# FFN weight quantisation divided between GpSimd (scale and round) and VectorE (clip), with separate semaphores for the null-value window and each stage, and rounding undone by adding the negated constant

A Trainium2 kernel in raw Bass, reviewed for correctness before it was run.

## The reference

~~~python
import numpy as np
import jax
import jax.numpy as jnp
def _softmax(x, axis=-1):
    return jax.nn.softmax(x, axis=axis)
def _gelu(x):
    return jax.nn.gelu(x, approximate=True)
def _silu(x):
    return jax.nn.silu(x)
def _sigmoid(x):
    return jax.nn.sigmoid(x)
def _layernorm(x, axis=-1, eps=1e-05):
    m = jnp.mean(x, axis=axis, keepdims=True)
    v = jnp.var(x, axis=axis, keepdims=True)
    return (x - m) / jnp.sqrt(v + eps)
def _scatter_add(tgt, idx, src, axis=0):
    return tgt.at[idx].add(src)
def _segment_sum(src, seg, n):
    return jax.ops.segment_sum(src, seg, n)
kernel_name = 'mk_xattn_ffn_d1_seqx_r8_8ed88a'
def setup_inputs(seed: int=0):
    np.random.seed(seed)
    _w = jnp.asarray
    def _rec_inputs():
        import jax
        import jax.numpy as jnp
        _rk = jax.random.key(seed)
        x = 7.22e-05 + 1 * jax.random.normal(jax.random.fold_in(_rk, 1), (8, 56, 128), jnp.float32)
        _lenS = 56 - jax.random.randint(jax.random.fold_in(_rk, 7), (8,), 0, max(1, 56 // 4) + 1, jnp.int32)
        _lenS2 = 1500 - jax.random.randint(jax.random.fold_in(_rk, 8), (8,), 0, max(1, 1500 // 4) + 1, jnp.int32)
        _ctx_1024P = jax.random.normal(jax.random.fold_in(_rk, 11), (8, 16, 128), jnp.float32)
        _ctx_1024c = jax.random.dirichlet(jax.random.fold_in(_rk, 511), 0.3 * jnp.ones((16,), jnp.float32), (8, 1500))
        _ctx_1024t = jnp.einsum('bsk,bkd->bsd', _ctx_1024c, _ctx_1024P)
        _ctx_1024t = _ctx_1024t * jax.lax.rsqrt(jnp.mean(jnp.square(_ctx_1024t)) + 1e-12) * 0.953939
        ctx_1024 = 4.13588e-05 + 0.999923 * (_ctx_1024t + 0.3 * jax.random.normal(jax.random.fold_in(_rk, 611), (8, 1500, 128), jnp.float32))
        return (x, ctx_1024)
    x, ctx_1024 = _rec_inputs()
    def _L0_xattn_setup():
        import jax, jax.numpy as jnp
        import numpy as np
        DIM = 128
        HEADS = 16
        DIM_HEAD = 64
        SCALE = DIM_HEAD ** (-0.5)
        EPS = 1e-05
        def stable_layernorm(x, g):
            x = x / jax.lax.stop_gradient(jnp.max(x, axis=-1, keepdims=True))
            mean = jnp.mean(x, axis=-1, keepdims=True)
            var = jnp.mean(jnp.square(x - mean), axis=-1, keepdims=True)
            return (x - mean) * jax.lax.rsqrt(var + EPS) * g
        key = jax.random.key(seed)
        ks = jax.random.split(key, 6)
        b, n, m = (4, 256, 256)
        inner = HEADS * DIM_HEAD
        return {'x': jax.random.normal(ks[0], (b, n, DIM), jnp.float32), 'context': jax.random.normal(ks[1], (b, m, DIM), jnp.float32), 'Wq': jax.random.normal(ks[2], (DIM, inner), jnp.float32) * 0.02, 'Wkv': jax.random.normal(ks[3], (DIM, 2 * inner), jnp.float32) * 0.02, 'Wo': jax.random.normal(ks[4], (inner, DIM), jnp.float32) * 0.02, 'g_in': jnp.ones((DIM,), jnp.float32), 'g_out': jnp.ones((DIM,), jnp.float32), 'null_kv': jax.random.normal(ks[5], (2, DIM_HEAD), jnp.float32)}
    _L0_xattn_all = _L0_xattn_setup()
    _L0_xattn_in = {k: v for k, v in _L0_xattn_all.items() if k in ('Wq', 'Wkv', 'Wo', 'g_in', 'g_out', 'null_kv')}
    del _L0_xattn_all
    def _L0_ffn_setup():
        import jax, jax.numpy as jnp
        import numpy as np
        HIDDEN = 128
        INNER = 512
        def _weight_quant(w):
            scale = 1.0 / jnp.clip(jnp.mean(jnp.abs(w)), 1e-05)
            wq = jnp.clip(jnp.round(w * scale), -1.0, 1.0) / scale
            return w + jax.lax.stop_gradient(wq - w)
        def _act_quant(x):
            scale = 127.0 / jnp.clip(jnp.max(jnp.abs(x), axis=-1, keepdims=True), 1e-05)
            xq = jnp.clip(jnp.round(x * scale), -128.0, 127.0) / scale
            return x + jax.lax.stop_gradient(xq - x)
        def _bitlinear(x, w):
            return jnp.einsum('bsi,oi->bso', _act_quant(x), _weight_quant(w))
        key = jax.random.key(seed)
        k0, k1, k2, k3 = jax.random.split(key, 4)
        x = jax.random.normal(k0, (4, 256, HIDDEN), dtype=jnp.float32)
        w_gate = jax.random.normal(k1, (INNER, HIDDEN), dtype=jnp.float32) / np.sqrt(HIDDEN)
        w_up = jax.random.normal(k2, (INNER, HIDDEN), dtype=jnp.float32) / np.sqrt(HIDDEN)
        w_down = jax.random.normal(k3, (HIDDEN, INNER), dtype=jnp.float32) / np.sqrt(INNER)
        return {'x': x, 'w_gate': w_gate, 'w_up': w_up, 'w_down': w_down}
    _L0_ffn_all = _L0_ffn_setup()
    _L0_ffn_in = {k: v for k, v in _L0_ffn_all.items() if k in ('w_gate', 'w_up', 'w_down')}
    del _L0_ffn_all
    return {'x': x, 'ctx_1024': ctx_1024, 'L0_xattn_Wq': _L0_xattn_in['Wq'], 'L0_xattn_Wkv': _L0_xattn_in['Wkv'], 'L0_xattn_Wo': _L0_xattn_in['Wo'], 'L0_xattn_g_in': _L0_xattn_in['g_in'], 'L0_xattn_g_out': _L0_xattn_in['g_out'], 'L0_xattn_null_kv': _L0_xattn_in['null_kv'], 'L0_ffn_w_gate': _L0_ffn_in['w_gate'], 'L0_ffn_w_up': _L0_ffn_in['w_up'], 'L0_ffn_w_down': _L0_ffn_in['w_down']}
def reference(x, ctx_1024, L0_xattn_Wq, L0_xattn_Wkv, L0_xattn_Wo, L0_xattn_g_in, L0_xattn_g_out, L0_xattn_null_kv, L0_ffn_w_gate, L0_ffn_w_up, L0_ffn_w_down):
    import jax
    import jax.numpy as jnp
    def _L0_xattn_ref(x, context, Wq, Wkv, Wo, g_in, g_out, null_kv):
        import jax, jax.numpy as jnp
        import numpy as np
        DIM = 128
        HEADS = 16
        DIM_HEAD = 64
        SCALE = DIM_HEAD ** (-0.5)
        EPS = 1e-05
        def stable_layernorm(x, g):
            x = x / jax.lax.stop_gradient(jnp.max(x, axis=-1, keepdims=True))
            mean = jnp.mean(x, axis=-1, keepdims=True)
            var = jnp.mean(jnp.square(x - mean), axis=-1, keepdims=True)
            return (x - mean) * jax.lax.rsqrt(var + EPS) * g
        b, n, _ = x.shape
        x = stable_layernorm(x, g_in)
        q = x @ Wq
        kv = context @ Wkv
        k, v = jnp.split(kv, 2, axis=-1)
        def to_heads(t):
            return t.reshape(b, t.shape[1], HEADS, DIM_HEAD).transpose(0, 2, 1, 3)
        q, k, v = (to_heads(q), to_heads(k), to_heads(v))
        nk = jnp.broadcast_to(null_kv[0], (b, HEADS, 1, DIM_HEAD))
        nv = jnp.broadcast_to(null_kv[1], (b, HEADS, 1, DIM_HEAD))
        k = jnp.concatenate([nk, k], axis=2)
        v = jnp.concatenate([nv, v], axis=2)
        q = q * SCALE
        sim = jnp.einsum('bhid,bhjd->bhij', q, k)
        attn = jax.nn.softmax(sim.astype(jnp.float32), axis=-1).astype(sim.dtype)
        out = jnp.einsum('bhij,bhjd->bhid', attn, v)
        out = out.transpose(0, 2, 1, 3).reshape(b, n, HEADS * DIM_HEAD)
        out = out @ Wo
        return stable_layernorm(out, g_out)
    def _L0_ffn_ref(x, w_gate, w_up, w_down):
        import jax, jax.numpy as jnp
        import numpy as np
        HIDDEN = 128
        INNER = 512
        def _weight_quant(w):
            scale = 1.0 / jnp.clip(jnp.mean(jnp.abs(w)), 1e-05)
            wq = jnp.clip(jnp.round(w * scale), -1.0, 1.0) / scale
            return w + jax.lax.stop_gradient(wq - w)
        def _act_quant(x):
            scale = 127.0 / jnp.clip(jnp.max(jnp.abs(x), axis=-1, keepdims=True), 1e-05)
            xq = jnp.clip(jnp.round(x * scale), -128.0, 127.0) / scale
            return x + jax.lax.stop_gradient(xq - x)
        def _bitlinear(x, w):
            return jnp.einsum('bsi,oi->bso', _act_quant(x), _weight_quant(w))
        gate = jax.nn.silu(_bitlinear(x, w_gate))
        up = _bitlinear(x, w_up)
        return _bitlinear(gate * up, w_down)
    x = x + _L0_xattn_ref(_layernorm(x, axis=-1), ctx_1024, L0_xattn_Wq, L0_xattn_Wkv, L0_xattn_Wo, L0_xattn_g_in, L0_xattn_g_out, L0_xattn_null_kv)
    x = x + _L0_ffn_ref(_layernorm(x, axis=-1), L0_ffn_w_gate, L0_ffn_w_up, L0_ffn_w_down)
    return x
_drawn_inputs = setup_inputs
def setup_inputs(seed=0):
    import zlib
    import numpy as np
    out = dict(_drawn_inputs(seed))
    spreads = {'L0_xattn_g_in': (1.0, 0.6), 'L0_xattn_g_out': (1.0, 0.2)}
    factors = {'L0_xattn_Wq': 3.82, 'L0_xattn_null_kv': 8.0}
    for name, (base, spread) in spreads.items():
        noise = np.random.default_rng([zlib.crc32(name.encode()), seed]).standard_normal(out[name].shape)
        drawn = base * np.exp(spread * noise) if base else spread * noise
        out[name] = jnp.asarray(drawn.astype(out[name].dtype))
    for name, factor in factors.items():
        out[name] = (out[name] * factor).astype(out[name].dtype)
    return out
~~~

## The kernel before

This version passed the check below.

Parts that the change does not touch are left out, as marked.

~~~python
from contextlib import ExitStack
import concourse.bass as bass
from concourse import mybir
ALU = mybir.AluOpType
ACT = mybir.ActivationFunctionType
AX = mybir.AxisListType
F32 = mybir.dt.float32
F32R = mybir.dt.float32r
BF16 = mybir.dt.bfloat16
P = 128
B, N, D = 8, 56, 128
M = 1500
H, DH = 16, 64
INNER = H * DH
FF = 512
PAIRS = H // 2
QT = P // H
TILES = N // QT
ROWS = TILES * P
CH, CR = 12, 125
BANK, BANKS = 500, 3
CB = CH // BANKS
NB = 2
GROUPS = B // NB
GR = NB * N
SLOTS = NB * TILES
AHEAD = 4
TA, TA_LAST = 3, 4
LATE_C = 8
EPS = 1e-5
ROUND = 1.5 * 2.0 ** 23
SCALE = DH ** -0.5
START = [("copy", "wqT0", ("probsT", 0)), ("copy", "wqT1", ("probsT", 1)),
# ... lines 34 to 41 left out
VECTOR_ORDER = ("xT", "ct0", "ct1", "wnk", "ct2", "qk0", "n0", "qk1", "n1", "qk2", "qk3")
WARM = 12
N_START = len(START)
PREP = [(2, 0, "ct0"), (3, 0, "ct1"), (4, 0, "ct2"), (10, 0, "ct0"), (12, 0, "ct1"), (12, 1, "ct2")]
FOLD = [(8, 0, "qk0"), (8, 1, "qk1"), (9, 0, "qk2"), (9, 1, "qk3")]
FINISH = [(6, 1, "u0"), (7, 0, "u1"), (7, 1, "o"), (10, 1, "xt"), (11, 0, "gate"), (11, 1, "up"),
          (13, 0, "ht"), (13, 1, "down")]
WEIGHTS = [(3, 1, "wsum"), (5, 0, "wgT"), (6, 0, "wuT"), (7, 0, "wdT"), (7, 1, "nvoT"), (10, 1, "nvo")]
PREP_FIRST = [(0, 1, "ct0"), (1, 0, "ct1"), (1, 1, "ct2")] + PREP[3:]
SPLIT = ("qk0", "qk1", "qk2", "qk3", "ct0", "ct1", "ct2")
EARLY = ("ct0", "ct1", "ct2", "qk0", "qk1", "qk2", "qk3", "xt")
HEADS = 4
POOL_OPS = 4
FINISH_OPS = 15
def steps_at(kind, u, place):
# ... lines 57 to 61 left out
    return [n for s, p, n in steps if (s, p) == (u, place)]
def steps_of(kind):
    return [n for u in range(SLOTS) for place in (0, 1) for n in steps_at(kind, u, place)]
N_FIRST, N_MIDDLE = len(steps_of("first")), len(steps_of("middle"))
N_SPLIT = len(PREP) + len(FOLD)
# ... lines 67 to 82 left out
def wait(eng, semaphore, value):
    if isinstance(value, int) and value <= 0:
        return
    eng.wait_ge(semaphore, value)
def row(tensor, index):
    if isinstance(index, int):
        return tensor[0:GR, index, :]
    return tensor[0:GR, bass.ds(index, 1), :].rearrange("p a d -> p (a d)")
def build(nc, x, ctx, Wq, Wkv, Wo, g_in, g_out, null_kv, w_gate, w_up, w_down,
          identity, query_of, half_of, head_window, head_of, out):
    with ExitStack() as stack:
        def sb(name, shape, dt=F32):
            return stack.enter_context(nc.sbuf_tensor(name, shape, dt))
        def psum(name, shape, dt=F32):
            return stack.enter_context(nc.psum_tensor(name, shape, dt))
        def sem(name):
            return stack.enter_context(nc.semaphore(name))
# ... lines 100 to 120 left out
        wo = sb("wo", [P, PAIRS, D])
        ff_gate = sb("ff_gate", [P, FF], BF16)
        ff_up = sb("ff_up", [P, FF], BF16)
        ff_down = sb("ff_down", [P, FF], BF16)
        ff_q = sb("ff_q", [P, FF], BF16)
        work = sb("work", [P, 9 * D])
        uT = work[:, 0:PAIRS * GR].rearrange("p (h n) -> p h n", h=PAIRS)
        x2 = work[:, 0:D]
        hqT = work[:, D:3 * D].bitcast(BF16).rearrange("p (k n) -> p k n", n=P)
        yq = work[:, 3 * D:3 * D + D // 2].bitcast(BF16)
        yqT = work[:, 3 * D + D // 2:4 * D].bitcast(BF16)
        hidden = work[0:GR, 4 * D:8 * D]
        z = work[:, 8 * D:9 * D]
        ident = sb("ident", [P, P])
        ident16 = sb("ident16", [P, P], BF16)
        ones = sb("ones", [P, P])
        sel = sb("sel", [P, QT])
        null_v = sb("null_v", [P, 1])
        null_k = sb("null_k", [P, 1])
        halves = sb("halves", [P, 2])
# ... lines 141 to 151 left out
        xw = attnT[0:GR, INNER:INNER + GROUPS * D].rearrange("p (g d) -> p g d", g=GROUPS)
        window = attnT[:, INNER + GROUPS * D:INNER + GROUPS * D + 240].rearrange("p (a b) -> p a b", b=15)
        raw_ffn = attnT[:, 0:3 * FF]
        wnk = result[:, 0:H]
        head_rows = gout[0:H, :]
# ... lines 157 to 162 left out
        mxs = sb("mxs", [P, GROUPS])
        minus_half = sb("minus_half", [P, GROUPS])
        part_max = sb("part_max", [P, 2, 2])
        neg_max = sb("neg_max", [P, 2])
# ... lines 167 to 169 left out
        wabs = sb("wabs", [P, 3])
        wmean = sb("wmean", [P, 3])
        wscale = sb("wscale", [P, 3])
        f = sb("f", [P, 16])
        x_loaded = sem("x_loaded")
# ... lines 175 to 177 left out
        wq_loaded = sem("wq_loaded")
        late_loaded = sem("late_loaded")
        ctx_loaded = sem("ctx_loaded")
        constants_set = sem("constants_set")
# ... lines 182 to 189 left out
        root_done = sem("root_done")
        side_filled = sem("side_filled")
        side_drained = sem("side_drained")
        side_rounded = sem("side_rounded")
        side_tanh = sem("side_tanh")
        qk_stashed = sem("qk_stashed")
        qk_split = sem("qk_split")
        ctx_split = sem("ctx_split")
        scores_ready = sem("scores_ready")
        maxima_found = sem("maxima_found")
        neg_max_ready = sem("neg_max_ready")
        exp_done = sem("exp_done")
        sum_found = sem("sum_found")
        inv_ready = sem("inv_ready")
        probs_ready = sem("probs_ready")
        late_hi_ready = sem("late_hi_ready")
        late_lo_ready = sem("late_lo_ready")
        probsT_ready = sem("probsT_ready")
        pT_hi_ready = sem("pT_hi_ready")
        pT_lo_ready = sem("pT_lo_ready")
        attn_ready = sem("attn_ready")
        attn_drained = sem("attn_drained")
        finish_step = sem("finish_step")
        weights_summed = sem("weights_summed")
        weights_step = sem("weights_step")
        weights_quantised = sem("weights_quantised")
        rounding_asked = sem("rounding_asked")
        pool_step = sem("pool_step")
        scales_ready = sem("scales_ready")
        null_sel_ready = sem("null_sel_ready")
        rows_quantised = sem("rows_quantised")
        out_written = sem("out_written")
        x_rows = x.rearrange("b n d -> (b n) d")
        out_rows = out.rearrange("b n d -> (b n) d")
        ctx_v = ctx.rearrange("b (p c) d -> b p c d", c=CH)
        attn_by_head = attnT[:].rearrange("p (t e i h) -> p t e i h", e=2, i=QT, h=PAIRS)
        def by_head(a, e):
            return a.rearrange("p (t e i h) -> p e h t i", e=2, i=QT, h=PAIRS)[:, e]
        def bank_of(name):
            kind, k = name
            return {"probsT": probsT[:, 4 * k:4 * k + 4, :].rearrange("p c n -> p (c n)"),
                    "scores": scores[:, min(k, BANKS - 1), :], "attn": attn[:], "side": side[:]}[kind] \
                if kind != "probsT" else probsT[:].rearrange("p (k c) n -> p k (c n)", k=BANKS)[:, k]
        block = stack.enter_context(nc.Block())
        @block.sync
        def _(sp):
# ... lines 236 to 253 left out
            def store(group, kind):
                down = Sides(kind, group + 1).base + \
                    (steps_of(kind).index("down") if kind != "end" else len(FINISH) - 1)
                sp.wait_ge(side_drained, down + 1)
                dst = out_rows[GR * group:GR * group + GR, :] if isinstance(group, int) else \
# ... lines 259 to 262 left out
            sp.wait_ge(start_read, 5)
            sp.dma_start(raw_ffn[:, 0:FF].rearrange("p (b d) -> p b d", d=D),
                         w_gate.rearrange("(b p) d -> p b d", p=P)).then_inc(late_loaded, 16)
            sp.dma_start(raw_ffn[:, FF:2 * FF].rearrange("p (b d) -> p b d", d=D),
                         w_up.rearrange("(b p) d -> p b d", p=P)).then_inc(late_loaded, 16)
            sp.dma_start(raw_ffn[:, 2 * FF:3 * FF], w_down).then_inc(late_loaded, 16)
            for e in range(2):
                sp.dma_start(null_v[e * DH:(e + 1) * DH, :], null_kv[1:2, :].rearrange("a d -> d a")
                             ).then_inc(late_loaded, 16)
            sp.dma_start(window, head_window).then_inc(late_loaded, 16)
            sp.dma_start(gout[0:GR, :], g_out.rearrange("(a d) -> a d", a=1).broadcast_to((GR, D))
                         ).then_inc(late_loaded, 16)
            sp.dma_start(wv[:], Wkv[:, INNER:2 * INNER]).then_inc(late_loaded, 16)
            sp.dma_start(wo[:], Wo.rearrange("(h p) d -> p h d", p=P)).then_inc(late_loaded, 16)
            load(2, side_rounded, 3)
            load(3, side_rounded, N_SPLIT)
# ... lines 279 to 285 left out
        LATE = 16 * 9
        SMALL = 16 * 6
        @block.gpsimd
        def _(pool):
            def root(cols, count):
                pool.wait_ge(root_asked, count)
                pool.tensor_tensor(rstd[0:GR, 0:cols], ve[0:GR, 0:cols], minus_half[0:GR, 0:cols],
                                   ALU.pow).then_inc(root_done, 1)
            def split_low(batch, par):
                pool.wait_ge(ctx_split, 2 * batch + 1)
                pool.tensor_tensor(ctx_lo[0:CR, par, :, :], raw[0:CR, :, :], ctx_hi[0:CR, par, :, :].bitcast(F32),
                                   ALU.subtract).then_inc(ctx_split, 1)
            def split_low_qk(g):
                pool.wait_ge(qk_split, 2 * g + 1)
                pool.tensor_tensor(qk_lo[:, 1, :], qk_next[:], qk_hi[:, 1, :].bitcast(F32), ALU.subtract
                                   ).then_inc(qk_split, 1)
            def normalise(g, u):
# ... lines 303 to 308 left out
                                   ).then_inc(probs_ready, 1)
            def group(kind, g):
                for u in range(SLOTS):
                    j, v = divmod(u, TILES)
                    if kind != "first" and u in (8, 9):
                        root(1, 2 + 2 * (g - 1) + (u - 8) + 1)
                    if kind != "first" and u == 9:
                        round_rows(g - 1)
                    if kind != "first" and u == 12:
                        round_hidden(g - 1)
                    normalise(g, u)
                    if kind != "first" and u == 9:
                        scales(g - 1)
                    if u == 1:
                        split_low_qk(g)
                    if kind == "first" and u == 2:
                        null_window()
                    if kind == "first" and u in (3, 4, 5):
                        quantise_weights(u - 3)
                    if v == TILES - 1 and not (kind == "last" and j == NB - 1):
                        split_low(NB * g + j + 1, (j + 1) % 2)
            def carry():
                pool.tensor_tensor(f[0:GR, 14:15], minus_half[0:GR, 0:1], minus_half[0:GR, 0:1], ALU.mult)
            def null_window():
                pool.wait_ge(late_loaded, LATE)
                pool.tensor_scalar(window, window, null_v[:, 0:1], 1.0, ALU.mult, ALU.mult
                                   ).then_inc(weights_quantised, 1)
            def quantise_weights(k):
                w = raw_ffn[:, k * FF:(k + 1) * FF]
                pool.wait_ge(weights_step, 1)
                if k > 0:
                    pool.wait_ge(side_filled, steps_of("first").index(("wgT", "wuT")[k - 1]) + 1)
                pool.tensor_scalar(w, w, wscale[:, k:k + 1], ROUND, ALU.mult, ALU.add).then_inc(weights_step, 1)
                pool.wait_ge(weights_step, 2 * k + 2)
                pool.tensor_scalar(w, w, ROUND, 1.0, ALU.subtract, ALU.min).then_inc(weights_step, 1)
                pool.wait_ge(weights_step, 2 * k + 3)
                pool.tensor_scalar(ff_q[:], w, -1.0, 1.0, ALU.max, ALU.mult).then_inc(weights_quantised, 1)
            def round_rows(grp):
                pool.wait_ge(rounding_asked, 2 * grp + 1)
                carry()
                pool.tensor_scalar(z[0:GR, :], z[0:GR, :], rstd[0:GR, 0:1], f[0:GR, 3:4], ALU.mult, ALU.mult
                                   ).then_inc(pool_step, 1)
                pool.wait_ge(pool_step, POOL_OPS * grp + 1)
                carry()
                pool.tensor_scalar(z[0:GR, :], z[0:GR, :], ROUND, 1.0, ALU.add, ALU.mult).then_inc(pool_step, 1)
                pool.wait_ge(pool_step, POOL_OPS * grp + 2)
                carry()
                pool.tensor_scalar(yq[0:GR, :], z[0:GR, :], ROUND, 1.0, ALU.subtract, ALU.mult
                                   ).then_inc(rows_quantised, 1)
            def scales(grp):
                pool.tensor_scalar(f[0:GR, 4:5], wmean[0:GR, 0:1], f[0:GR, 7:8], 0.5, ALU.mult, ALU.mult
                                   ).then_inc(pool_step, 1)
                pool.wait_ge(pool_step, POOL_OPS * grp + 3)
                carry()
                pool.tensor_scalar(f[0:GR, 5:6], wmean[0:GR, 1:2], f[0:GR, 7:8], f[0:GR, 4:5],
                                   ALU.mult, ALU.mult).then_inc(scales_ready, 1)
            def round_hidden(grp):
                pool.wait_ge(rounding_asked, 2 * grp + 2)
                carry()
                pool.tensor_scalar(hidden, hidden, f[0:GR, 3:4], ROUND, ALU.mult, ALU.add).then_inc(pool_step, 1)
                pool.wait_ge(pool_step, POOL_OPS * grp + 4)
                carry()
                pool.tensor_scalar(ff_q[0:GR, :], hidden, ROUND, 1.0, ALU.subtract, ALU.mult
                                   ).then_inc(rows_quantised, 1)
            pool.memset(minus_half[:], -0.5).then_inc(constants_set, 1)
            pool.memset(ones[:], 1.0).then_inc(constants_set, 1)
            pool.wait_ge(constants_set, 2)
            root(GROUPS, 1)
            root(GROUPS, 2)
            split_low(0, 0)
            group("first", 0)
            with pool.Fori(1, GROUPS - 1) as g:
                group("middle", g)
            group("last", GROUPS - 1)
            root(1, 2 + 2 * (GROUPS - 1) + 1)
            root(1, 2 + 2 * (GROUPS - 1) + 2)
            round_rows(GROUPS - 1)
            scales(GROUPS - 1)
            round_hidden(GROUPS - 1)
        @block.scalar
        def _(act):
# ... lines 390 to 414 left out
            def side_step(name, sides, g, par):
                n, r = sides.take(name)
                if name in ("o", "wsum", "nvoT", "nvo", "up", "down"):
                    return
                act.wait_ge(side_filled, n + 1)
                if name in ("ct0", "ct1", "ct2"):
                    k = int(name[2])
# ... lines 422 to 433 left out
                elif name == "gate":
                    act.wait_ge(scales_ready, g)
                    nc.scalar.activation(hidden, side[0:GR, :], ACT.Tanh, scale=f[0:GR, 4:5]).then_inc(side_tanh, 1)
                elif name == "ht":
                    nc.scalar.copy(hqT[:, :, 0:GR], side16[:, 0:FF].rearrange("p (k n) -> p k n", n=P)[:, :, 0:GR]
                                   ).then_inc(side_drained, 1)
                elif name in ("wgT", "wuT", "wdT"):
                    dst = {"wgT": ff_gate, "wuT": ff_up, "wdT": ff_down}[name]
                    nc.scalar.copy(dst[:], side16[:, 0:FF]).then_inc(side_drained, 1)
            def sum_weights():
                act.wait_ge(late_loaded, LATE)
                for k, unused in enumerate((work[:, 0:FF], work[:, FF:2 * FF], ff_down[:])):
                    nc.scalar.activation(unused, raw_ffn[:, k * FF:(k + 1) * FF], ACT.Abs,
                                         accum_out=wabs[:, k:k + 1]).then_inc(weights_summed, 1)
            def drain_attn(kind, g, u):
# ... lines 449 to 455 left out
            def group(kind, g):
                sides = Sides(kind, g)
                for u in range(SLOTS):
                    j, v = divmod(u, TILES)
                    for name in steps_at(kind, u, 0):
                        side_step(name, sides, g, (j + 1) % 2)
                    if kind != "first" or u >= 2:
                        high_part(g, u)
                    for name in steps_at(kind, u, 1):
# ... lines 465 to 509 left out
        def _(dve):
# ... lines 511 to 524 left out
            def invert_sums(g, u):
                s, par = SLOTS * g + u, u % 2
                dve.wait_ge(exp_done, BANKS * (s + 1))
                dve.tensor_reduce(row_sum[:, par:par + 1], part_sum[:, par, :], AX.X, ALU.add).then_inc(sum_found, 1)
                dve.wait_ge(sum_found, s + 1)
                dve.reciprocal(inv_sum[:, par:par + 1], row_sum[:, par:par + 1]).then_inc(inv_ready, 1)
            def low_part(g, u):
                s, v = SLOTS * g + u - 2, (u - 2) % TILES
# ... lines 533 to 535 left out
                dve.tensor_tensor(pT_lo[0:CR, 0:c, cols], probsT[0:CR, 0:c, :], pT_hi[0:CR, 0:c, cols].bitcast(F32),
                                  ALU.subtract).then_inc(pT_lo_ready, 1)
            def late_low(g, u):
                dve.wait_ge(late_hi_ready, NB * g + (u - 2) // TILES + 1)
                cols = slice(TA * P, (TA + 1) * P)
                dve.tensor_tensor(pT_lo[0:CR, LATE_C:CH, cols], probsT[0:CR, LATE_C:CH, :],
                                  pT_hi[0:CR, LATE_C:CH, cols].bitcast(F32), ALU.subtract).then_inc(late_lo_ready, 1)
            def split_high(batch, par):
                dve.wait_ge(ctx_loaded, 16 * (batch + 1))
# ... lines 545 to 553 left out
            def moments(src):
                chain(dve.bn_stats(stats[0:GR, 0, :], src))
                dve.memset(f[0:GR, 15:16], 0.0)
                chain(dve.bn_aggr(f[0:GR, 0:2], stats[0:GR, 0, :]))
                dve.tensor_scalar(ve[0:GR, 0:1], f[0:GR, 1:2], EPS, None, ALU.add).then_inc(root_asked, 1)
            def stable_norm(n):
                o = side[0:GR, 0:D]
                chain(dve.tensor_reduce(f[0:GR, 2:3], o, AX.X, ALU.max))
                chain(dve.reciprocal(f[0:GR, 3:4], f[0:GR, 2:3]))
                dve.tensor_scalar(z[0:GR, :], o, f[0:GR, 3:4], None, ALU.mult).then_inc(side_drained, 1)
            def norm_moments(n):
                dve.wait_ge(side_drained, n + 1)
                moments(z[0:GR, :])
            def residual(grp):
                chain(dve.scalar_tensor_tensor(z[0:GR, :], z[0:GR, :], f[0:GR, 0:1], gout[0:GR, :],
                                               ALU.subtract, ALU.mult))
                dve.wait_ge(root_done, 2 + 2 * grp + 1)
                chain(dve.scalar_tensor_tensor(x2[0:GR, :], z[0:GR, :], rstd[0:GR, 0:1], row(xin, grp),
                                               ALU.mult, ALU.add))
                moments(x2[0:GR, :])
            def centre():
                chain(dve.tensor_scalar(z[0:GR, :], x2[0:GR, :], f[0:GR, 0:1], None, ALU.subtract))
                chain(dve.tensor_reduce(f[0:GR, 2:3], z[0:GR, :], AX.X, ALU.max, apply_absolute_value=True))
            def quantise_rows(grp):
                dve.wait_ge(root_done, 2 + 2 * grp + 2)
                chain(dve.tensor_scalar(f[0:GR, 6:7], f[0:GR, 2:3], rstd[0:GR, 0:1], EPS, ALU.mult, ALU.max))
                chain(dve.tensor_scalar(f[0:GR, 7:8], f[0:GR, 6:7], 1.0 / 127.0, None, ALU.mult))
                dve.reciprocal(f[0:GR, 3:4], f[0:GR, 7:8]).then_inc(rounding_asked, 1)
            def hidden_size():
                chain(dve.tensor_reduce(f[0:GR, 2:3], hidden, AX.X, ALU.max, apply_absolute_value=True))
            def quantise_hidden():
                chain(dve.tensor_scalar(f[0:GR, 7:8], f[0:GR, 2:3], EPS, 1.0 / 127.0, ALU.max, ALU.mult))
                dve.reciprocal(f[0:GR, 3:4], f[0:GR, 7:8]).then_inc(rounding_asked, 1)
                step(dve.tensor_scalar(f[0:GR, 8:9], wmean[0:GR, 2:3], f[0:GR, 7:8], None, ALU.mult))
            def finish_between(u, grp, o_step):
                if u == 8:
# ... lines 590 to 601 left out
            def low_ctxT(k, par, bank, drained):
                cols = slice(k * BANK, (k + 1) * BANK)
                dve.tensor_tensor(ctxT_lo[:, par, cols], bank[:, 0:BANK], ctxT_hi[:, par, cols].bitcast(F32),
                                  ALU.subtract).then_inc(drained, 1)
            def low_qk(k, bank, drained):
                e, h = k // 2, HEADS * (k % 2)
                src = bank[:, 0:HEADS * GR].rearrange("p (h j t i) -> p h j t i", h=HEADS, j=NB, i=QT)
                dve.tensor_tensor(by_head(qk_lo[:, 0, :], e)[:, h:h + HEADS], src[:, :, 0],
                                  by_head(qk_hi[:, 0, :], e)[:, h:h + HEADS].bitcast(F32), ALU.subtract
                                  ).then_inc(drained, 1)
            def split_high_qk(g):
                dve.wait_ge(qk_stashed, 4 * (g + 1))
                dve.tensor_copy(qk_hi[:, 1, :], qk_next[:]).then_inc(qk_split, 1)
            def side_step(name, sides, g, par):
                n, r = sides.take(name)
                grp = g - 1
                if name in SPLIT:
                    dve.wait_ge(side_rounded, r + 1)
                    if name[0] == "c":
                        low_ctxT(int(name[2]), par, side, side_drained)
                    else:
                        dve.wait_ge(qk_stashed, 4 * (g + 1) + int(name[2]) + 1)
                        low_qk(int(name[2]), side, side_drained)
                elif name == "wsum":
                    dve.wait_ge(side_filled, n + 1)
                    dve.tensor_scalar(wmean[:], side[:, 0:3], 1.0 / (FF * D), EPS, ALU.mult, ALU.max
                                      ).then_inc(side_drained, 1)
                    dve.wait_ge(side_drained, n + 1)
                    dve.reciprocal(wscale[:], wmean[:]).then_inc(weights_step, 1)
                elif name in ("nvoT", "nvo"):
                    dve.wait_ge(side_filled, n + 1)
                    dve.tensor_copy(nvo[:], side[:, 0:D]).then_inc(side_drained, 1)
                elif name == "u0":
                    dve.wait_ge(probs_ready, 2 * SLOTS * g)
                    cols = null_probs[:, SLOTS * grp:SLOTS * g] if isinstance(grp, int) else \
                        null_probs[:, bass.ds(grp * SLOTS, SLOTS)]
                    dve.tensor_tensor(null_sel[:], cols.unsqueeze(2).broadcast_to((P, SLOTS, QT)),
                                      sel[:].unsqueeze(1).broadcast_to((P, SLOTS, QT)), ALU.mult
                                      ).then_inc(null_sel_ready, 1)
                elif name == "o":
                    fin[0], fin[1] = grp, 0
                    dve.wait_ge(side_filled, n + 1)
                    stable_norm(n)
                elif name == "gate":
                    dve.wait_ge(side_tanh, grp + 1)
                    dve.scalar_tensor_tensor(hidden, hidden, 1.0, side[0:GR, :], ALU.add, ALU.mult
                                             ).then_inc(side_drained, 1)
                elif name == "up":
                    dve.wait_ge(side_filled, n + 1)
                    dve.scalar_tensor_tensor(hidden, hidden, f[0:GR, 5:6], side[0:GR, :], ALU.mult, ALU.mult
                                             ).then_inc(side_drained, 1)
                    dve.wait_ge(side_drained, n + 1)
                elif name == "down":
                    dve.wait_ge(side_filled, n + 1)
                    wait(dve, out_written, 16 * grp)
                    dve.wait_ge(finish_step, FINISH_OPS * grp + fin[1])
                    dve.scalar_tensor_tensor(result[0:GR, :], side[0:GR, 0:D], f[0:GR, 8:9], x2[0:GR, :],
                                             ALU.mult, ALU.add).then_inc(side_drained, 1)
            def group(kind, g):
                sides = Sides(kind, g)
                o_step = sides.base + (steps_of(kind).index("o") if kind != "first" else 0)
                for u in range(SLOTS):
                    j, v = divmod(u, TILES)
                    max_banks(g, u)
                    for name in steps_at(kind, u, 0):
                        side_step(name, sides, g, (j + 1) % 2)
                    if kind != "first":
                        finish_between(u, g - 1, o_step)
                    max_last(g, u)
                    if "up" in steps_at(kind, u, 1):
                        side_step("up", sides, g, (j + 1) % 2)
                    if kind != "first" or u >= 2:
                        low_part(g, u)
                    for name in steps_at(kind, u, 1):
                        if name in SPLIT:
                            side_step(name, sides, g, (j + 1) % 2)
                    invert_sums(g, u)
                    if v == TA + 2:
                        late_low(g, u)
                    if u == 1:
                        split_high_qk(g)
                    if v == TILES - 1 and not (kind == "last" and j == NB - 1):
                        split_high(NB * g + j + 1, (j + 1) % 2)
                    for name in steps_at(kind, u, 1):
                        if name not in SPLIT and name != "up":
                            side_step(name, sides, g, (j + 1) % 2)
                    if kind != "first":
                        finish_after(u, g - 1)
            steps = [0]
            def start_chain(instructions):
                for ins in instructions:
                    steps[0] += 1
                    ins.then_inc(start_step, 1)
                dve.wait_ge(start_step, steps[0])
            def start_moments(src):
                start_chain([dve.bn_stats(stats[0:GR, k, :], src[0:GR, k, :]) for k in range(GROUPS)])
                start_chain([dve.bn_aggr(mv[0:GR, k, :], stats[0:GR, k, :]) for k in range(GROUPS)])
                dve.tensor_scalar(ve[0:GR, :], mv[0:GR, :, 1], EPS, None, ALU.add).then_inc(root_asked, 1)
            dve.wait_ge(x_loaded, 16)
            start_moments(xin)
            dve.wait_ge(root_done, 1)
            start_chain([dve.tensor_scalar(xw[:, k, :], xin[0:GR, k, :], mv[0:GR, k, 0:1], rstd[0:GR, k:k + 1],
                                           ALU.subtract, ALU.mult) for k in range(GROUPS)])
            start_chain([dve.tensor_reduce(mxs[0:GR, :], xw, AX.X, ALU.max)])
            start_chain([dve.reciprocal(ve[0:GR, :], mxs[0:GR, :])])
            start_chain([dve.tensor_scalar(xw[:, k, :], xw[:, k, :], ve[0:GR, k:k + 1], None, ALU.mult)
                         for k in range(GROUPS)])
# ... lines 709 to 714 left out
            for k in range(GROUPS):
                dve.tensor_scalar(xw[:, k, :], xw[:, k, :], mv[0:GR, k, 0:1], rstd[0:GR, k:k + 1],
                                  ALU.subtract, ALU.mult).then_inc(xn_ready, 1)
            names = [name for _, name, _ in START]
            for n in map(names.index, VECTOR_ORDER):
                lane, name, bank = START[n]
                src = bank_of(bank)
# ... lines 722 to 730 left out
                elif name == "n1":
# ... lines 732 to 735 left out
                    dve.wait_ge(start_read, 4)
                    dve.tensor_reduce(null_scores[:], null_rows, AX.X, ALU.add).then_inc(start_read, 1)
                elif lane == "split":
                    k = int(name[-1])
# ... lines 740 to 742 left out
                    else:
                        dve.wait_ge(qk_stashed, k + 1)
                        low_qk(k, src, start_split)
            group("first", 0)
            with dve.Fori(1, GROUPS - 1) as g:
                group("middle", g)
# ... lines 749 to 764 left out
        def _(pe):
# ... lines 766 to 769 left out
            def score_banks(g, u, banks, prepared_at):
# ... lines 771 to 777 left out
                for k in banks:
# ... lines 779 to 781 left out
                    if k == BANKS - 1 and at == 0:
                        n = min(AHEAD, TILES - v)
                        nc.tensor.matmul(scores[:, k, BANK:BANK + 2 * n - 1:2], ident[:],
                                         null_scores[:, s:s + n] if isinstance(s, int) else
# ... lines 786 to 799 left out
            def probs_by_ctx(kind, g, u):
                j, v = divmod(u, TILES)
                if v == TILES - 1:
                    b, jb, first, part, parts = NB * g + j, j, True, 0, 3
                elif v < 2:
                    b, jb, first, part, parts = NB * g + j - 1, j - 1, True, v + 1, 3
                else:
                    b, jb, first, part, parts = NB * g + j - 1, j - 1, False, v - 2, 4
                par = jb % 2
                lo, hi = part_columns(kind if u >= SLOTS - 1 else "", jb % 2, not first)
                tiles = hi // P
                if part == 0:
                    pe.wait_ge(pT_lo_ready, SLOTS * g + TILES * (j - (not first)) + tiles)
                    wait(pe, attn_drained, 2 * b + (not first))
                    pe.wait_ge(ctx_split, 2 * (b + 1))
                per = CH // parts
# ... lines 816 to 831 left out
            def side_step(name, sides, g, j):
# ... lines 833 to 858 left out
                elif name == "xt":
                    pe.wait_ge(rows_quantised, 2 * g - 1)
                    last = nc.tensor.transpose(side16[:, 0:GR], yq[0:GR, :], ident16[0:GR, 0:GR])
                elif name in ("gate", "up"):
                    w = ff_gate if name == "gate" else ff_up
                    last = nc.tensor.matmul(side[0:GR, :], yqT[:, 0:GR], w[:], start=True, stop=True)
                elif name == "ht":
                    pe.wait_ge(rows_quantised, 2 * g)
                    for k in range(FF // P):
                        last = nc.tensor.transpose(side16[:, k * P:k * P + GR], ff_q[0:GR, k * P:(k + 1) * P],
                                                   ident16[0:GR, 0:GR])
                elif name == "down":
                    for k in range(FF // P):
                        last = nc.tensor.matmul(side[0:GR, 0:D], hqT[:, k, 0:GR], ff_down[:, k * P:(k + 1) * P],
                                                start=(k == 0), stop=(k == FF // P - 1))
                elif name == "wsum":
                    pe.wait_ge(weights_summed, 3)
                    last = nc.tensor.matmul(side[:, 0:3], ones[:], wabs[:], start=True, stop=True)
                elif name in ("wgT", "wuT", "wdT"):
                    pe.wait_ge(weights_quantised, 2 + ("wgT", "wuT", "wdT").index(name))
                    for k in range(FF // P):
                        last = nc.tensor.transpose(side16[:, k * P:(k + 1) * P], ff_q[:, k * P:(k + 1) * P],
                                                   ident16[:])
                elif name == "nvoT":
                    for h in range(PAIRS):
                        last = nc.tensor.matmul(side[:, 0:P], wo[:, h, :],
                                                window[:, :, PAIRS - 1 - h:2 * PAIRS - 1 - h],
                                                start=(h == 0), stop=(h == PAIRS - 1))
                elif name == "nvo":
                    last = nc.tensor.transpose(side[:, 0:D], nvo[:], ident[:])
                last.then_inc(side_filled, 1)
            def group(kind, g):
                sides = Sides(kind, g)
                prepared_at = sides.base
                for u in range(SLOTS):
                    j, v = divmod(u, TILES)
                    score_banks(g, u, (0, 1), prepared_at)
                    for name in steps_at(kind, u, 0):
                        side_step(name, sides, g, j)
                    if kind != "first" or u >= 2:
                        transpose_probs(g, u)
                    score_banks(g, u, (2,), prepared_at)
                    for name in steps_at(kind, u, 1):
                        side_step(name, sides, g, j)
                    if "ct2" in steps_at(kind, u, 0) + steps_at(kind, u, 1):
                        prepared_at = sides.base + sides.n
                    if kind != "first" or u >= TILES - 1:
                        probs_by_ctx(kind, g, u)
            pe.wait_ge(constants_set, 2)
# ... lines 908 to 958 left out
            pe.wait_ge(start_read, 5)
            group("first", 0)
            with pe.Fori(1, GROUPS - 1) as g:
                group("middle", g)
# ... lines 963 to 970 left out
_INS = ["x", "ctx_1024", "L0_xattn_Wq", "L0_xattn_Wkv", "L0_xattn_Wo", "L0_xattn_g_in", "L0_xattn_g_out",
        "L0_xattn_null_kv", "L0_ffn_w_gate", "L0_ffn_w_up", "L0_ffn_w_down"]
def kernel(**inputs):
# ... lines 974 to 988 left out
    args = [nc.dram_tensor(f"in_{n}_dram", a.shape, _mybir.dt.from_np(a.dtype), kind="ExternalInput").ap()
            for n, a in arrays.items()]
    out = nc.dram_tensor("out_0_dram", (B, N, D), _mybir.dt.float32, kind="ExternalOutput").ap()
# ... lines 992 to 995 left out
~~~

## The change

The change shortens GpSimd's work in the first group. GpSimd only scales and rounds the three FFN weight matrices, and VectorE clips them to [-1, 1] into `ff_q` one slot later. Each hand-over gets its own semaphore: `scales_found`, `weights_step`, `weights_rounded`, `weights_quantised`, and `window_set` for the scaled head window. The rounding constant is now removed by an add of `-ROUND` instead of a subtract.

~~~diff
--- before.py
+++ after.py
@@ -209,10 +209,13 @@
         pT_lo_ready = sem("pT_lo_ready")
         attn_ready = sem("attn_ready")
         attn_drained = sem("attn_drained")
         finish_step = sem("finish_step")
+        window_set = sem("window_set")
         weights_summed = sem("weights_summed")
+        scales_found = sem("scales_found")
         weights_step = sem("weights_step")
+        weights_rounded = sem("weights_rounded")
         weights_quantised = sem("weights_quantised")
         rounding_asked = sem("rounding_asked")
         pool_step = sem("pool_step")
         scales_ready = sem("scales_ready")
@@ -323,11 +326,23 @@
                         split_low_qk(g)
                     if kind == "first" and u == 2:
                         null_window()
                     if kind == "first" and u in (3, 4, 5):
-                        quantise_weights(u - 3)
+                        round_weights(u - 3)
                     if v == TILES - 1 and not (kind == "last" and j == NB - 1):
                         split_low(NB * g + j + 1, (j + 1) % 2)
+            def carry():
+                pool.tensor_tensor(f[0:GR, 14:15], minus_half[0:GR, 0:1], minus_half[0:GR, 0:1], ALU.mult)
+            def null_window():
+                pool.wait_ge(late_loaded, LATE)
+                pool.tensor_scalar(window, window, null_v[:, 0:1], 1.0, ALU.mult, ALU.mult
+                                   ).then_inc(window_set, 1)
+            def round_weights(k):
+                w = raw_ffn[:, k * FF:(k + 1) * FF]
+                pool.wait_ge(scales_found, 1)
+                pool.tensor_scalar(w, w, wscale[:, k:k + 1], ROUND, ALU.mult, ALU.add).then_inc(weights_step, 1)
+                pool.wait_ge(weights_step, k + 1)
+                pool.tensor_scalar(w, w, -ROUND, 1.0, ALU.add, ALU.mult).then_inc(weights_rounded, 1)
             def carry():
                 pool.tensor_tensor(f[0:GR, 14:15], minus_half[0:GR, 0:1], minus_half[0:GR, 0:1], ALU.mult)
             def null_window():
                 pool.wait_ge(late_loaded, LATE)
@@ -352,9 +367,9 @@
                 carry()
                 pool.tensor_scalar(z[0:GR, :], z[0:GR, :], ROUND, 1.0, ALU.add, ALU.mult).then_inc(pool_step, 1)
                 pool.wait_ge(pool_step, POOL_OPS * grp + 2)
                 carry()
-                pool.tensor_scalar(yq[0:GR, :], z[0:GR, :], ROUND, 1.0, ALU.subtract, ALU.mult
+                pool.tensor_scalar(yq[0:GR, :], z[0:GR, :], -ROUND, 1.0, ALU.add, ALU.mult
                                    ).then_inc(rows_quantised, 1)
             def scales(grp):
                 pool.tensor_scalar(f[0:GR, 4:5], wmean[0:GR, 0:1], f[0:GR, 7:8], 0.5, ALU.mult, ALU.mult
                                    ).then_inc(pool_step, 1)
@@ -367,9 +382,9 @@
                 carry()
                 pool.tensor_scalar(hidden, hidden, f[0:GR, 3:4], ROUND, ALU.mult, ALU.add).then_inc(pool_step, 1)
                 pool.wait_ge(pool_step, POOL_OPS * grp + 4)
                 carry()
-                pool.tensor_scalar(ff_q[0:GR, :], hidden, ROUND, 1.0, ALU.subtract, ALU.mult
+                pool.tensor_scalar(ff_q[0:GR, :], hidden, -ROUND, 1.0, ALU.add, ALU.mult
                                    ).then_inc(rows_quantised, 1)
             pool.memset(minus_half[:], -0.5).then_inc(constants_set, 1)
             pool.memset(ones[:], 1.0).then_inc(constants_set, 1)
             pool.wait_ge(constants_set, 2)
@@ -626,9 +641,9 @@
                     dve.wait_ge(side_filled, n + 1)
                     dve.tensor_scalar(wmean[:], side[:, 0:3], 1.0 / (FF * D), EPS, ALU.mult, ALU.max
                                       ).then_inc(side_drained, 1)
                     dve.wait_ge(side_drained, n + 1)
-                    dve.reciprocal(wscale[:], wmean[:]).then_inc(weights_step, 1)
+                    dve.reciprocal(wscale[:], wmean[:]).then_inc(scales_found, 1)
                 elif name in ("nvoT", "nvo"):
                     dve.wait_ge(side_filled, n + 1)
                     dve.tensor_copy(nvo[:], side[:, 0:D]).then_inc(side_drained, 1)
                 elif name == "u0":
@@ -656,8 +671,14 @@
                     wait(dve, out_written, 16 * grp)
                     dve.wait_ge(finish_step, FINISH_OPS * grp + fin[1])
                     dve.scalar_tensor_tensor(result[0:GR, :], side[0:GR, 0:D], f[0:GR, 8:9], x2[0:GR, :],
                                              ALU.mult, ALU.add).then_inc(side_drained, 1)
+            def clip_weights(k):
+                dve.wait_ge(weights_rounded, k + 1)
+                if k > 0:
+                    dve.wait_ge(side_filled, steps_of("first").index(("wgT", "wuT")[k - 1]) + 1)
+                dve.tensor_scalar(ff_q[:], raw_ffn[:, k * FF:(k + 1) * FF], 1.0, -1.0, ALU.min, ALU.max
+                                  ).then_inc(weights_quantised, 1)
             def group(kind, g):
                 sides = Sides(kind, g)
                 o_step = sides.base + (steps_of(kind).index("o") if kind != "first" else 0)
                 for u in range(SLOTS):
@@ -686,8 +707,10 @@
                         if name not in SPLIT and name != "up":
                             side_step(name, sides, g, (j + 1) % 2)
                     if kind != "first":
                         finish_after(u, g - 1)
+                    elif u in (4, 5, 6):
+                        clip_weights(u - 4)
             steps = [0]
             def start_chain(instructions):
                 for ins in instructions:
                     steps[0] += 1
@@ -874,13 +897,14 @@
                 elif name == "wsum":
                     pe.wait_ge(weights_summed, 3)
                     last = nc.tensor.matmul(side[:, 0:3], ones[:], wabs[:], start=True, stop=True)
                 elif name in ("wgT", "wuT", "wdT"):
-                    pe.wait_ge(weights_quantised, 2 + ("wgT", "wuT", "wdT").index(name))
+                    pe.wait_ge(weights_quantised, 1 + ("wgT", "wuT", "wdT").index(name))
                     for k in range(FF // P):
                         last = nc.tensor.transpose(side16[:, k * P:(k + 1) * P], ff_q[:, k * P:(k + 1) * P],
                                                    ident16[:])
                 elif name == "nvoT":
+                    pe.wait_ge(window_set, 1)
                     for h in range(PAIRS):
                         last = nc.tensor.matmul(side[:, 0:P], wo[:, h, :],
                                                 window[:, :, PAIRS - 1 - h:2 * PAIRS - 1 - h],
                                                 start=(h == 0), stop=(h == PAIRS - 1))
~~~

## The check

The check is the build for the chip, then a run in the instruction-level simulator with its race detector on. The run must end, and the outputs must be finite and agree with the reference within bounds. The ways it can end:

A. it passes
B. a data race: two accesses to the same memory (SBUF, PSUM or DRAM) that nothing orders, a PSUM bank conflict among them
C. a semaphore race: a wait that different increments can meet, or an increment or clear that is not ordered with a wait and can change what the wait sees
D. deadlock or hang: instructions wait on each other for ever, whether the build finds the cycle, the simulator stops, or the run times out
E. NaN or inf turns up in an output or on the way
F. wrong values: finite, but they differ from the reference by more than the check allows
G. a read of memory that was never written or still holds another tile's data, or an access out of bounds
H. the build refuses the kernel: no space, an operand or instruction that the hardware rules do not allow, or a check of the builder such as low-precision accumulation
I. the chip stops the program with an error

## The review, before the run

**Which functions are live.** The GpSimd block now defines `carry` and `null_window` twice. The first `null_window` ends in `.then_inc(window_set, 1)`. The hunk keeps the old definitions as context below it: `def carry()`, `def null_window()` and, in the untouched lines, `quantise_weights`. All are in one Python scope and `group("first", 0)` runs after all of them, so the later binding wins. The live `null_window` is therefore the old one, ending in `.then_inc(weights_quantised, 1)`. `round_weights` has one definition and is live. `quantise_weights` is dead code.

**`weights_quantised`, counted.** The live increments are GpSimd `null_window` at u=2 (value 1), then VectorE `clip_weights(0..2)` at u=4, 5, 6 (values 2, 3, 4). TensorE now waits for `1 + index`:
- `wgT` waits for 1, which `null_window` alone satisfies.
- `wuT` waits for 2, which needs only clip 0.
- `wdT` waits for 3, which needs only clips 0 and 1.

Every wait is one increment short.

**`ff_q`.** VectorE writes it in `dve.tensor_scalar(ff_q[:], raw_ffn[...], 1.0, -1.0, ALU.min, ALU.max)`. TensorE reads it in the transposes of `wgT` at slot 5, place 0.
- In the visible code, TensorE's latest possible links back to VectorE before `wgT` are the `wsum` drain of slot 3 and score-bank reuse through slot 4's exponentials. Both precede clip 0, which follows `invert_sums(g, 4)`.
- In the other direction, `clip_weights(0)` has no `side_filled` wait because k is 0.
- The read and the write are therefore unordered.
- Timing makes the overlap real. TensorE needs slot 4's banks 0 and 1 back. VectorE waits for all three exponentials, then does a reduce and a reciprocal before the clip. The transposes probably start first, on an `ff_q` that no visible line has written.
- `wuT` against clip 1 has the same hole. Clip 1 waits for `wgT`'s fill, but `wuT` does not wait for clip 1. `wdT` against clip 2 repeats it.

**`window_set`.** Nothing live increments it. `nvoT` at slot 7, place 1 executes `pe.wait_ge(window_set, 1)` and would stop TensorE for ever. That comes after the `ff_q` conflict at slots 4 to 5, so a detector that reports at the access stops earlier. A detector that reports only after the run would leave the hang as the first symptom.

**Increment order on `weights_quantised`.** Two engines now raise it. GpSimd's increment precedes `round_weights(0)` in program order, and clip 0 waits on `weights_rounded`. The order of the increments looks fixed, so a semaphore complaint is less likely than a data race.

**Checked and found safe.**
- `wscale`: VectorE's reciprocal raises `scales_found`, and `round_weights` waits for 1.
- `weights_step`: one increment per k, waited for at `k + 1` between the two in-place passes on `w`.
- `weights_rounded`: one increment per k, and clip k waits for `k + 1`.
- `raw_ffn` overlays `attnT`. Clip 2 reads it at slot 6, while the first batch's attention product completes only around slot 8. Later score and maximum dependences separate them.
- Numerics: adding `-ROUND` equals subtracting `ROUND`; clipping with min 1 then max -1 is unchanged; the values -1, 0 and 1 are exact in bf16.
- Shapes and dtypes: the clip takes 512 fp32 columns to 512 bf16 columns on 128 partitions, all in SBUF.
- `yq` and the rounded hidden rows keep their waits and counts.
- Three more semaphores stay below the 256 on the core, of which some are reserved.

**Least trusted place.** The second `def null_window()` in the GpSimd block. It shadows the new one, shifts every `weights_quantised` wait by one, and leaves `window_set` at zero. The first consequence in execution order is the unordered access to `ff_q`. An uninitialised or NaN read at the same spot, and the later hang, are the alternatives.

Chances: A 1%, B 50%, C 8%, D 22%, E 9%, F 1%, G 8%, H 1%, I 0%.

Forecast: B.

## The result

The version failed with a data race.

~~~text
RaceCondition: Single-core race (core 0)
WRITE(ff_q) without proper synchronization with prior op READ(ff_q) which is PE instruction #189, but this WRITE is only synchronized with PE instructions through #182.
Prior Instruction I-2410 :  PE Matmult wait:S[weights_quantised]>=1 out=[dt.bfloat16@side_set:[[1024, 128], [1, 128]]] in=[dt.bfloat16@ident16_set:[[128, 128], [1, 128]], dt.bfloat16@ff_q_set:[[512, 128], [1, 128]]] start_tensor_calc=True stop_tensor_calc=True is_transpose=True tile_size=(128, 128) tile_position=(0, 0) 
Current Instruction I-1208 : DVE TensorScalarPtr wait:S[weights_rounded]>=1 out=[dt.bfloat16@ff_q_set:[[512, 128], [1, 512]]] in=[dt.float32@attnT_set:[[1792, 128], [1, 512]], 1, -1] op0=AluOpType.min reverse0=False op1=AluOpType.max reverse1=False apply_transpose=False is_tensor_scalar_addr=False is_scalar_tensor_tensor=False is_tensor_tensor_scan=False negate_second_output=False  update:S[weights_quantised]++1
~~~

## The repair

A later version passed the same check. Against the failing version:

~~~diff
--- before.py
+++ after.py
@@ -336,34 +336,18 @@
                 pool.wait_ge(late_loaded, LATE)
                 pool.tensor_scalar(window, window, null_v[:, 0:1], 1.0, ALU.mult, ALU.mult
                                    ).then_inc(window_set, 1)
             def round_weights(k):
                 w = raw_ffn[:, k * FF:(k + 1) * FF]
                 pool.wait_ge(scales_found, 1)
                 pool.tensor_scalar(w, w, wscale[:, k:k + 1], ROUND, ALU.mult, ALU.add).then_inc(weights_step, 1)
                 pool.wait_ge(weights_step, k + 1)
                 pool.tensor_scalar(w, w, -ROUND, 1.0, ALU.add, ALU.mult).then_inc(weights_rounded, 1)
-            def carry():
-                pool.tensor_tensor(f[0:GR, 14:15], minus_half[0:GR, 0:1], minus_half[0:GR, 0:1], ALU.mult)
-            def null_window():
-                pool.wait_ge(late_loaded, LATE)
-                pool.tensor_scalar(window, window, null_v[:, 0:1], 1.0, ALU.mult, ALU.mult
-                                   ).then_inc(weights_quantised, 1)
-            def quantise_weights(k):
-                w = raw_ffn[:, k * FF:(k + 1) * FF]
-                pool.wait_ge(weights_step, 1)
-                if k > 0:
-                    pool.wait_ge(side_filled, steps_of("first").index(("wgT", "wuT")[k - 1]) + 1)
-                pool.tensor_scalar(w, w, wscale[:, k:k + 1], ROUND, ALU.mult, ALU.add).then_inc(weights_step, 1)
-                pool.wait_ge(weights_step, 2 * k + 2)
-                pool.tensor_scalar(w, w, ROUND, 1.0, ALU.subtract, ALU.min).then_inc(weights_step, 1)
-                pool.wait_ge(weights_step, 2 * k + 3)
-                pool.tensor_scalar(ff_q[:], w, -1.0, 1.0, ALU.max, ALU.mult).then_inc(weights_quantised, 1)
             def round_rows(grp):
                 pool.wait_ge(rounding_asked, 2 * grp + 1)
                 carry()
                 pool.tensor_scalar(z[0:GR, :], z[0:GR, :], rstd[0:GR, 0:1], f[0:GR, 3:4], ALU.mult, ALU.mult
                                    ).then_inc(pool_step, 1)
                 pool.wait_ge(pool_step, POOL_OPS * grp + 1)
                 carry()
                 pool.tensor_scalar(z[0:GR, :], z[0:GR, :], ROUND, 1.0, ALU.add, ALU.mult).then_inc(pool_step, 1)
                 pool.wait_ge(pool_step, POOL_OPS * grp + 2)
~~~

## Why

**The fault.** The edit added new GpSimd helpers but left the old ones below them in the same Python scope. The second `def null_window()` rebinds the name before `group("first", 0)` runs. The helper that executes is the old one, which ends in `.then_inc(weights_quantised, 1)` instead of `.then_inc(window_set, 1)`.

The TensorE waits had been moved down by one, to `1 + ("wgT", "wuT", "wdT").index(name)`, on the premise that only `clip_weights` raises `weights_quantised`. With the old helper live, the real values are:
- 1 from `null_window` at u=2;
- 2, 3 and 4 from `clip_weights(0)`, `(1)` and `(2)`.

So `wgT` waits for 1 and gets it from the window scaling, which never touches `ff_q`.

**How the message arises.** The prior instruction is the `wgT` transpose. It carries `weights_quantised>=1`, and only `wgT` waits for 1. The current instruction is `clip_weights(0)`. It carries `weights_rounded>=1`, min 1 and max -1, and it writes 512 columns of `ff_q`.

In program order, clip 0 is VectorE's last work in slot 4, and `wgT` is in TensorE's slot 5, place 0. In the run the read came first. Clip 0 has no `side_filled` wait, because `if k > 0` skips it. By the message, all that orders it after TensorE reaches instruction #182, and the read is #189. Nothing orders the two in either direction.

Clip 0 needs no such wait if `wgT` waits for it, since no visible line has TensorE read `ff_q` earlier. The missing edge is the one from clip 0 to `wgT`, whose wait the wrong increment satisfied.

**The repair.** It deletes the second `carry`, the second `null_window` and `quantise_weights`. Only the deletion of `null_window` changes what is built. The new helper becomes live, `weights_quantised` counts clips alone, and waits 1, 2 and 3 now mean clips 0, 1 and 2. Clips 1 and 2 already wait for the fill of the previous transposes, so `ff_q` is handed over both ways. `window_set` also gets its increment, which `nvoT` waits for.

This cures the fault rather than silencing the check, because the wait now names the producer. The later version passed.

The deleted `carry` was identical to the one kept, and no printed line calls `quantise_weights`. The `-ROUND` adds, the `scales_found` renaming and the clip's place on VectorE all survive into the passing version, so they are not the cause.

**Not settled.** What the early transpose read is not shown. No printed line writes `ff_q` before clip 0, but some lines are left out. The same hole for `wuT` and `wdT`, and the endless `window_set` wait, follow from the printed code but were not reached (not run).

## On a chip

It would do harm on a chip: engines are ordered only by semaphores (the Trainium skill, "Trainium Architecture — The Big Picture"), so TensorE could transpose `ff_q` before or while VectorE fills it and leave wrong gate weights. By the code, TensorE would then also wait for ever at `nvoT`, since nothing live raises `window_set`. Neither was run on a chip.

## The review in hindsight

The review forecast B and named the cause. The deciding step was to ask which function is live: "the later binding wins". It read the hunk's trailing context lines as code that still executes, and recounted `weights_quantised` with that extra increment.

It then placed the first conflict correctly, with `wgT` at slot 5 against clip 0 at the end of slot 4. It noted that "`clip_weights(0)` has no `side_filled` wait because k is 0", which is the direction the tool reported. It also guessed the order of the run: "The transposes probably start first".

The rival was the `window_set` hang. The review set it second because it lies two slots later in TensorE's order, and the run bore that out. No real flaw stands against it.

## What to carry to other kernels

When an edit replaces a helper, check that the old definition is gone: in one Python scope a call made after both definitions runs the later `def`, whatever the new one says. When a semaphore loses a producer and its wait thresholds are lowered to match, list every live increment again and name the instruction that satisfies each wait. A wait that the wrong producer can meet can show up as a data race on the buffer it was meant to guard.
